# A change to a kernel

A Trainium2 kernel in raw Bass. Each change is traced through the code before it is run; then its result is given, and at the end why.

## The inputs

From the reference program:

~~~python
kernel_name = 'mk_flamingo_gated_d2_seqx_r8_11a623'
~~~

The reference program's inputs, by name, type and shape:

~~~text
x: float32 [16, 128, 128]
ctx_1024: float32 [16, 128, 128]
g_xattn: float32 [2]
g_ffn: float32 [2]
L0_xattn_Wq: float32 [128, 128]
L0_xattn_bq: float32 [128]
L0_xattn_Wk: float32 [128, 128]
L0_xattn_bk: float32 [128]
L0_xattn_Wv: float32 [128, 128]
L0_xattn_bv: float32 [128]
L0_xattn_Wo: float32 [128, 128]
L0_xattn_bo: float32 [128]
L0_ffn_router_w: float32 [128, 8]
L0_ffn_router_b: float32 [8]
L0_ffn_w1: float32 [8, 128, 1024]
L0_ffn_w2: float32 [8, 512, 128]
L1_xattn_w_q: float32 [128, 128]
L1_xattn_w_k: float32 [128, 128]
L1_xattn_w_v: float32 [128, 128]
L1_xattn_w_o: float32 [128, 128]
L1_ffn_W1: float32 [8, 128, 512]
L1_ffn_b1: float32 [8, 512]
L1_ffn_W2: float32 [8, 512, 128]
L1_ffn_b2: float32 [8, 128]
~~~

## The kernel

This version passes the check below. Parts that the changes do not touch are left out, as marked.

~~~python
import numpy as np
import concourse.bass as bass
from concourse import mybir
from contextlib import ExitStack
class Chain:
    def __init__(self, eng, sem):
        self.eng, self.sem, self.k = eng, sem, 0
    def link(self, ins):
        ins.then_inc(self.sem, 1)
        self.k += 1
        self.eng.wait_ge(self.sem, self.k)
def wait(eng, sem, count):
    if count > 0:
        eng.wait_ge(sem, count)
FFN = (512, 512)
def build(nc, A, out):
# ... lines 17 to 19 left out
    NB, T, D = A["x"].shape
    H, HD = 16, 8
    NE = A["rw"].shape[1]
# ... lines 23 to 25 left out
    G, GB = 4, NB // 4
    GT = GB * T
    NTOK = NB * T
    KD = NTOK // T - 1
    K = NE + KD
    KP = K + 1
    TT = NTOK // T
    NI = 2 * TT + NE - 1
    NJ = NI + 1
    BLOCK = 8
    R = 4
    RW = 2 * R
    XR, AHEAD, FIRST = 8, 6, 4
    EPS = 1e-5
# ... lines 40 to 45 stand in the diff
    ROWS = 4
    ONES = 1.0019378662109375
# ... lines 48 to 54 stand in the diff
    def sem(name):
        return ctx.enter_context(nc.semaphore(name))
    def bc(ap, at, n):
        shape = list(ap.shape)
        return ap.unsqueeze(at).broadcast_to(shape[:at] + [n] + shape[at:])
    def scratch(name, shape, dt=f32):
        return nc.dram_tensor(name, shape, dt, kind="Internal").ap()
    with ctx:
# ... lines 63 to 65 left out
        rows_d = {k: scratch(f"rows_{k}_d", (NTOK, 2 * D)) for k in "bd"}
        back_d = scratch("back_d", (NTOK + K * T, D))
        b2pair_d = scratch("b2pair_d", (NE, D))
        bank = [ctx.enter_context(nc.psum_tensor(f"bank{i}", [128, 512], f32)) for i in range(4)]
        pairA = ctx.enter_context(nc.psum_tensor("pairA", [128, 2, 512], f32))
        pairB = ctx.enter_context(nc.psum_tensor("pairB", [128, 2, 512], f32))
# ... lines 72 to 76 left out
        before = sb("before", [128, 128], bf16)
# ... lines 78 to 80 left out
        iota_e = sb("iota_e", [128, NE])
        iota_tile = sb("iota_tile", [1, KD])
        first_of = sb("first_of", [128, NE])
        iota_p = sb("iota_p", [128, T])
        iota_pb = sb("iota_pb", [128, T], bf16)
        place_b = sb("place_b", [128, NB], bf16)
        part = sb("part", [128, 1])
        spare = sb("spare", [128, KP])
# ... lines 89 to 94 stand in the diff
        wq0, wk0, wv0, wo0 = (sb(n, [128, 128]) for n in ("wq0", "wk0", "wv0", "wo0"))
        wq1, wk1, wv1, wo1 = (sb(n, [128, 128]) for n in ("wq1", "wk1", "wv1", "wo1"))
        bqk = sb("bqk", [1, 2, 128])
        bo_row = sb("bo_row", [1, 128])
        bv_col = sb("bv_col", [128, 1])
        rw = sb("rw", [128, NE])
        rb = sb("rb", [128, NE])
        len_row = sb("len_row", [1, 128])
        b2a = sb("b2a", [NE, D])
        b2b = sb("b2b", [NE, D])
        x = sb("x", [128, NB, D])
        xn = sb("xn", [128, NB, D])
        ctx_s = sb("ctx_s", [128, NB, D])
        big = sb("big", [128, NB, 128])
        ctxT = sb("ctxT", [128, NTOK])
        vals = sb("vals", [128, NB, D])
# ... lines 111 to 125 left out
        an = sb("an", [128, D])
# ... lines 127 to 144 left out
        logit = sb("logit", [128, NB, NE])
        lw = sb("lw", [128, 3, NB, NE])
        oh = sb("oh", [128, NB, NE])
        ohb = sb("ohb", [128, NB + 1, NE], bf16)
        r16 = sb("r16", [128, 8, NB])
# ... lines 150 to 156 left out
        ohk = sb("ohk", [128, NB, 3, KP], bf16)
# ... lines 158 to 161 left out
        inv = sb("inv", [128, 4, KP])
        inv_i = sb("inv_i", [128, 2, KP], i32)
# ... lines 164 to 181 left out
        S = {}
        def s(name):
            if name not in S:
                S[name] = sem("s_" + name)
            return S[name]
        PE, DV, AC, SP, PO = [], [], [], [], []
        ch = {}
        def chain(eng, name):
            if name not in ch:
                ch[name] = Chain(eng, s("chain_" + name))
            return ch[name]
# ... lines 193 to 196 left out
        def rstd(eng, c, nth, lo=0, hi=NB):
            me, mo, ve, vo = (st[:, lo:hi, k] for k in (1, 4, 2, 5))
            diff, total, var, y, t, u, mean, nmr = (lnv[:, k, lo:hi] for k in range(8))
            eng.tensor_tensor(diff, me, mo, ALU.subtract)
            eng.tensor_tensor(total, me, mo, ALU.add)
            c.link(eng.tensor_tensor(var, ve, vo, ALU.add))
            eng.tensor_scalar(mean, total, 0.5, None, ALU.mult)
            c.link(eng.tensor_tensor(t, diff, diff, ALU.mult))
            c.link(eng.scalar_tensor_tensor(u, t, D / 4.0, var, ALU.mult, ALU.add))
            c.link(eng.tensor_scalar(var, u, VSCALE / D, VSCALE * EPS, ALU.mult, ALU.add))
            c.link(eng.tensor_scalar(lni[:, lo:hi], var.bitcast(i32), 1, None, ALU.logical_shift_right))
            c.link(eng.tensor_scalar(y.bitcast(i32), lni[:, lo:hi], -1.0, float(GUESS - 2 ** 31), ALU.mult, ALU.add))
            c.link(eng.tensor_tensor(t, y, y, ALU.mult))
            c.link(eng.tensor_tensor(u, t, var, ALU.mult))
            c.link(eng.scalar_tensor_tensor(y, u, -K2, y, ALU.add, ALU.mult))
            c.link(eng.tensor_tensor(t, y, y, ALU.mult))
            c.link(eng.tensor_tensor(u, t, var, ALU.mult))
            c.link(eng.scalar_tensor_tensor(t, u, -10.0 / (3.0 * K1 ** 2), u, ALU.add, ALU.mult))
            c.link(eng.scalar_tensor_tensor(y, t, 5.0 / K1 ** 4, y, ALU.add, ALU.mult))
            eng.scalar_tensor_tensor(nmr, mean, -1.0, y, ALU.mult, ALU.mult).then_inc(s("rstd"), 1)
            eng.wait_ge(s("rstd"), nth)
        def spread(eng, c, lo, hi):
            me, mo, ve, vo = (st[:, lo:hi, k] for k in (1, 4, 2, 5))
            less, diff, total, var, u, mean = (lnv[:, k, lo:hi] for k in (0, 1, 2, 4, 5, 6))
            eng.tensor_tensor(diff, me, mo, ALU.subtract)
            eng.tensor_tensor(total, me, mo, ALU.add)
            c.link(eng.scalar_tensor_tensor(var, ve, D * EPS, vo, ALU.add, ALU.add))
            eng.tensor_scalar(mean, total, 0.5, None, ALU.mult)
            eng.tensor_scalar(less, total, -0.5, None, ALU.mult)
            c.link(eng.scalar_tensor_tensor(u, diff, 0.25, diff, ALU.mult, ALU.mult))
            eng.scalar_tensor_tensor(var, var, 1.0 / D, u, ALU.mult, ALU.add).then_inc(s("spread"), 1)
        def root(eng, nth, lo, hi):
            eng.wait_ge(s("spread"), nth)
# ... lines 230 to 236 stand in the diff
            return eng.activation(xn[:, b, :], x[:, b, :], ACT.Identity, bias=NMR[:, b:b + 1], scale=RSTD[:, b:b + 1])
        xn_made = {name: 0 for name in "DAP"}
        def normalise(nth, who, own=True):
            before_ = dict(xn_made)
            for queue, name, one in ((DV, "D", norm_dve), (AC, "A", norm_act), (PO, "P", norm_dve)):
                mine = [j for j in range(GB) if who[j] == name]
                if not mine:
                    continue
                xn_made[name] += G
                def run(eng, mine=mine, name=name, one=one):
                    eng.wait_ge(s("rstd"), nth)
                    for g in range(G):
                        for j in mine:
                            i = one(eng, g * GB + j)
                        i.then_inc(s(f"xn{name}"), 1)
                if own or name != "D":
                    queue.append(run)
            def ready(eng, g):
                for name in sorted(set(who)):
                    eng.wait_ge(s(f"xn{name}"), before_[name] + g + 1)
            return ready
        def warm(eng, bank_, n):
            for _ in range(n):
                eng.matmul(bank_, onesb[:, :], fill_b[:, :], start=True, stop=True)
        def load_x(eng, g):
            eng.dma_start(x[:, g * GB:(g + 1) * GB, :], A["x"][g * GB:(g + 1) * GB].rearrange("b t d -> t b d")).then_inc(s(f"x_in{g}"), 16)
        def loads_sp(eng):
            for g in range(G // 2):
                load_x(eng, g)
            for n, t in (("wv0", wv0), ("wo0", wo0), ("wq0", wq0), ("wk0", wk0)):
                eng.dma_start(t[:, :], A[n]).then_inc(s("w0"), 16)
            eng.dma_start(bqk[:, 0, :], A["bq"]).then_inc(s("w0"), 16)
            eng.dma_start(bqk[:, 1, :], A["bk"]).then_inc(s("w0"), 16)
            eng.dma_start(bo_row[:, :], A["bo"]).then_inc(s("w0"), 16)
            eng.dma_start(bv_col[:, :], A["bv"]).then_inc(s("w0"), 16)
            for n, t in (("wk1", wk1), ("wv1", wv1), ("wq1", wq1), ("wo1", wo1)):
                eng.dma_start(t[:, :], A[n]).then_inc(s("w1"), 16)
            eng.dma_start(rw[:, :], A["rw"]).then_inc(s("w1"), 16)
            eng.dma_start(rb[:, :], A["rb"].broadcast_to((128, NE))).then_inc(s("w1"), 16)
            eng.dma_start(b2a[:, :], A["b2"]).then_inc(s("w1"), 16)
            eng.dma_start(b2b[0:NE - 1, :], A["b2"][1:NE, :]).then_inc(s("w1"), 16)
            eng.dma_start(b2b[NE - 1:NE, :], A["b2"][0:1, :]).then_inc(s("w1"), 16)
# ... lines 279 to 284 left out
        first_weights(A["wts0"], range(3))
        def loads_act(eng):
            for g in range(G // 2, G):
                load_x(eng, g)
            eng.dma_start(gates[:, :], A["gates"].broadcast_to((128, 4))).then_inc(s("gates"), 16)
            for g in range(G):
                eng.dma_start(ctx_s[:, g * GB:(g + 1) * GB, :], A["ctx"][g * GB:(g + 1) * GB].rearrange("b t d -> t b d")).then_inc(s(f"ctx{g}"), 16)
            eng.wait_ge(s("gates"), 16)
            eng.activation(tg[:, :], gates[:, :], ACT.Tanh).then_inc(s("tg"), 1)
        AC.append(loads_act)
        def consts(eng):
# ... lines 296 to 299 left out
            eng.affine_select(out=ident[:, :], in_=ident[:, :], compare_op=ALU.not_equal, fill=1.0,
                              base=0, pattern=[[-1, 128]], channel_multiplier=1).then_inc(s("first_consts"), 1)
# ... lines 302 to 305 left out
            eng.memset(len_row[:, :], float(T))
            eng.wait_ge(s("c0"), 2)
            eng.affine_select(out=onehot_b[:, :, :], in_=onehot_b[:, :, :], compare_op=ALU.not_equal, fill=1.0,
                              base=0, pattern=[[1, NB], [-1, NB]], channel_multiplier=0).then_inc(s("first_consts"), 1)
            eng.memset(before[:, :], 1.0)
            eng.iota(iota_e[:, :], pattern=[[1, NE]], base=0, channel_multiplier=0, allow_small_or_imprecise_dtypes=True)
            eng.iota(iota_tile[:, :], pattern=[[1, KD]], base=0, channel_multiplier=0, allow_small_or_imprecise_dtypes=True)
            eng.iota(first_of[:, :], pattern=[[-T, NE]], base=T * (NE - 1), channel_multiplier=0, allow_small_or_imprecise_dtypes=True)
            eng.iota(iota_p[:, :], pattern=[[1, T]], base=0, channel_multiplier=0, allow_small_or_imprecise_dtypes=True)
            eng.iota(iota_pb[:, :], pattern=[[1, T]], base=0, channel_multiplier=0, allow_small_or_imprecise_dtypes=True)
            eng.iota(part[:, :], pattern=[[0, 1]], base=0, channel_multiplier=1, allow_small_or_imprecise_dtypes=True)
            eng.iota(spare[:, :], pattern=[[T, KP]], base=NTOK, channel_multiplier=1, allow_small_or_imprecise_dtypes=True)
# ... lines 318 to 323 stand in the diff
            eng.wait_ge(s("c0"), 3)
            eng.affine_select(out=two_of[:, 1:2], in_=two_of[:, 1:2], compare_op=ALU.not_equal, fill=1000.0,
                              base=1 - TT, pattern=[[0, 1]], channel_multiplier=1)
            eng.affine_select(out=before[:, :], in_=before[:, :], compare_op=ALU.is_gt, fill=0.0,
                              base=0, pattern=[[1, 128]], channel_multiplier=-1)
# ... lines 329 to 344 left out
        PO.append(consts)
        def a_stats(eng):
            c = chain(eng, "dve")
            for b in range(NB):
                if b % GB == 0:
                    eng.wait_ge(s(f"x_in{b // GB}"), 16)
                i = stats(eng, slice(b, b + 1))
            c.link(i)
            rstd(eng, c, RSTD_A)
        DV.append(a_stats)
        def a_weights(eng):
            eng.wait_ge(s("first_consts"), 3)
            eng.tensor_tensor(ohr[:, :, :], onehot_b[:, :, :], bc(RSTD, 2, NB), ALU.mult).then_inc(s("ohr"), 1)
        DV.append(a_weights)
        def a_csum(eng):
            for g in range(G):
                eng.wait_ge(s("ctxT"), g + 1)
# ... lines 362 to 365 left out
        def a_pe(eng):
# ... lines 367 to 369 left out
            for g in range(G):
                eng.wait_ge(s(f"ctx{g}"), 16)
                if g >= 2:
                    eng.wait_ge(s("ctxT"), g - 1)
# ... lines 374 to 393 left out
            eng.wait_ge(s("ctxT"), G)
# ... lines 395 to 401 left out
        def a_act(eng):
            for g in range(G):
                eng.wait_ge(s("ctxTp"), g + 1)
                eng.activation(ctxT[:, g * GT:(g + 1) * GT], bank[g % 2], ACT.Copy).then_inc(s("ctxT"), 1)
            eng.wait_ge(s("a_products"), XSUM)
            eng.activation(sums[:, :], bank[4][0:NB, 0:D], ACT.Copy).then_inc(s("sums"), 1)
# ... lines 408 to 411 left out
            eng.activation(bvo[:, :], bank[3][:, 128:256], ACT.Copy, scale=tg[:, 0:1]).then_inc(s("wvo"), 1)
            eng.wait_ge(s("a_products"), SUMST)
            eng.activation(sumsT[:, 0, :], bank[5][:, 0:NB], ACT.Copy).then_inc(s("sumsT"), 1)
            eng.activation(wo1[:, :], wo1[:, :], ACT.Copy, scale=tg[:, 1:2])
            for g in range(G):
# ... lines 417 to 420 left out
                eng.activation(parts[:, g, 0, :], bank[g], ACT.Copy).then_inc(s("k1"), 1)
# ... lines 422 to 437 left out
        def a_pool(eng):
            eng.wait_ge(s("wvo"), 1)
            eng.wait_ge(s("a_products"), XSUM)
            eng.tensor_tensor(x[:, :, :], x[:, :, :], bc(bvo[:, :], 1, NB), ALU.add).then_inc(s("xb"), 1)
        PO.append(a_pool)
        def a_sp(eng):
# ... lines 444 to 447 left out
            for g in range(G):
                eng.dma_start(big[:, g * GB:(g + 1) * GB, :], src[:, g * GB:(g + 1) * GB, :]).then_inc(s(f"ctx{g}"), 16)
        SP.append(a_sp)
        first_weights(A["wts0"], range(3, NE))
        def k_act(eng):
            for g in range(G):
                eng.wait_ge(s("kr1"), g + 1)
                eng.activation(parts[:, g, 1, :], res[:, g % 2, :], ACT.Copy).then_inc(s("k2"), 1)
        AC.append(k_act)
        def k_dve(eng):
            def rest(g):
                eng.wait_ge(s("k2"), g + 1)
                eng.tensor_tensor(parts[:, g, 2, :], res[:, g % 2, :], parts[:, g, 1, :], ALU.subtract).then_inc(s("kp"), 1)
            for g in range(G):
# ... lines 462 to 465 left out
                eng.tensor_tensor(res[:, g % 2, :], bank[g], parts[:, g, 0, :], ALU.subtract).then_inc(s("kr1"), 1)
            rest(G - 2)
            rest(G - 1)
        DV.append(k_dve)
        def k_sp(eng):
            for g in range(G):
# ... lines 472 to 477 left out
        def ctxmix_pe(eng):
            def mixed(g):
# ... lines 480 to 482 left out
                for j in range(GB):
                    i = eng.matmul(bank[6 + g % 2][:, j * D:(j + 1) * D], gt[:, g % 2, j * T:(j + 1) * T], wvo[:, :], start=True, stop=True)
                i.then_inc(s("mix"), 1)
            for g in range(G):
# ... lines 487 to 489 left out
                for j in range(GB):
                    b = g * GB + j
                    i = eng.matmul(bank[4 + g % 2][:, j * T:(j + 1) * T], ctx_s[:, b, :], big[:, b, :], start=True, stop=True)
# ... lines 493 to 495 left out
            mixed(G - 1)
        PE.append(ctxmix_pe)
        def ctxmix_act(eng):
            for g in range(G):
                eng.wait_ge(s("gtp"), g + 1)
                if g >= 2:
# ... lines 502 to 507 stand in the diff
                eng.wait_ge(s("mix"), g + 1)
                v = x[:, g * GB:(g + 1) * GB, :].rearrange("p b d -> p (b d)")
                eng.tensor_tensor(v, bank[6 + g % 2], v, ALU.add).then_inc(s("x1"), 1)
# ... lines 511 to 517 stand in the diff
                for deco, steps in ((block.tensor, PE), (block.vector, DV), (block.scalar, AC), (block.sync, SP), (block.gpsimd, PO)):
                    def body(eng, steps=steps):
                        for f in steps:
                            f(eng)
                    deco(body)
        def nearest(eng, c, dst, src):
            c.link(eng.tensor_scalar(dst, src, ROUND, -ROUND, ALU.add, ALU.add))
# ... lines 525 to 548 stand in the diff
        def x1_out(eng):
            for g in range(G):
                eng.wait_ge(s("x1"), g + 1)
                row_out(eng, "b", g, 1, x)
        SP.append(x1_out)
        def rank_pe(nth):
            def pe(eng):
                eng.wait_ge(s("oh"), nth)
                eng.matmul(bank[3][:, 0:(NB + 1) * NE], before[:, :], ohb[:, :, :].rearrange("p b e -> p (b e)"), start=True, stop=False)
                for b in range(NB):
                    i = eng.matmul(bank[3][:, (b + 1) * NE:(NB + 1) * NE].rearrange("p (b e) -> p b e", e=NE), onesb[:, :],
                                   bc(ohb[:, b, :], 1, NB - b), start=False, stop=(b == NB - 1))
                if nth == 2:
                    eng.wait_ge(s("less"), 1)
                    eng.matmul(bank[2][:, 0:NE], onesb[:, :], less_s[:, 1:1 + NE], start=True, stop=True)
                    i = eng.matmul(bank[3][:, 0:NB * NE].rearrange("p (b e) -> p b e", e=NE), onesb[:, :],
                                   bc(less_s[:, 0:NE], 1, NB), start=False, stop=True, skip_group_check=True)
                i.then_inc(s("rank"), 1)
            PE.append(pe)
        def xn_out(tag, xn_ready):
            def sp(eng):
                for g in range(G):
                    xn_ready(eng, g)
                    row_out(eng, tag, g, 0, xn)
# ... lines 573 to 579 stand in the diff
                floor_div(eng, c, cnt[:, 0, :], cnt[:, 1, :], bank[3][:, NB * NE:(NB + 1) * NE], T, T - 1)
                c.link(eng.tensor_scalar(pre[:, 0, 4:4 + NE], cnt[:, 0, :], -1.0, 0.0, ALU.add, ALU.max))
                for n, d in enumerate((1, 2, 4)):
                    c.link(eng.tensor_tensor(pre[:, n + 1, 4:4 + NE], pre[:, n, 4:4 + NE], pre[:, n, 4 - d:4 + NE - d], ALU.add))
# ... lines 584 to 609 stand in the diff
                eng.tensor_copy(te_i[:, 1, :], te_r[:, 2, :]).then_inc(s("te"), 1)
                c.link(eng.tensor_scalar(inv[:, 1, :], inv[:, 0, :], -1.0, 1.0, ALU.mult, ALU.add))
                c.link(eng.tensor_tensor(inv[:, 2, :], inv[:, 1, :], spare[:, :], ALU.mult))
                eng.tensor_tensor(inv_i[:, 1, :], inv[:, 3, :], inv[:, 2, :], ALU.add).then_inc(s("scatter"), 1)
            DV.append(dve)
            def act(eng):
                eng.wait_ge(s("tile"), 1)
                eng.activation(ohk[:, :, 1, :], ohk[:, :, 0, :], ACT.Copy, scale=part[:, 0:1]).then_inc(s("hotk"), 1)
            AC.append(act)
            def pe2(eng):
                eng.wait_ge(s("hotk"), 1)
                eng.wait_ge(s("hotb"), 1)
                for b in range(NB):
                    if b % (NB // 2) == 0:
                        eng.wait_ge(s("hot"), 1 + b // (NB // 2))
                    i = eng.matmul(bank[4][:, 0:3 * KP], ohp[:, b, :], ohk[:, b, :, :].rearrange("p a k -> p (a k)"),
                                   start=(b == 0), stop=(b == NB - 1))
                i.then_inc(s("inv"), 1)
                warm(eng, bank[5], WARM[3])
            PE.append(pe2)
            xn_out("b", xn_ready)
        def route_d(xn_ready):
# ... lines 632 to 634 left out
            base, crossed, first, back = of_tile[:, 0:2], of_tile[:, 2:4], of_tile[:, 4:5], of_tile[:, 5:6]
            expert, wrap, away, low, gate = (job[:, k, :] for k in range(5))
            at_tile, at_back, segTp, of_job = bank[3][0:1, 0:NJ], bank[3][0:1, 64:64 + NJ], bank[3][0:TT, 128:128 + T], bank[3][:, 256:256 + NJ]
            def dve(eng):
                c = chain(eng, "dve")
                eng.wait_ge(s("rank"), 2)
                rank = bank[3][:, 0:NB * NE].rearrange("p (b e) -> p b e", e=NE)
                c.link(eng.tensor_tensor(lw[:, 2, :, :], rank, oh[:, :, :], ALU.mult))
                slot, q, tile = (r16[:, k, :] for k in (0, 6, 7))
                c.link(eng.reduce_sum(slot, lw[:, 2, :, :], AX))
                floor_div(eng, c, tile, q, slot, T)
                eng.tensor_tensor(ohk[:, :, 0, 0:KT], bc(iota_p[:, 0:KT], 1, NB), bc(tile, 2, KT), ALU.is_equal).then_inc(s("tile"), 1)
                eng.scalar_tensor_tensor(place_b[:, :], tile, -float(T), slot, ALU.mult, ALU.add).then_inc(s("tile"), 1)
                eng.wait_ge(s("tile"), 3)
                eng.tensor_tensor(ohk[:, :, 2, 0:KT], ohk[:, :, 0, 0:KT], bc(iota_pb[:, 0:NB], 2, KT), ALU.mult).then_inc(s("hotb"), 1)
                eng.wait_ge(s("tile"), 4)
                for half in (slice(0, NB // 2), slice(NB // 2, NB)):
                    eng.tensor_tensor(ohp[:, half, :], bc(iota_pb[:, :], 1, NB // 2), bc(place_b[:, half], 2, T), ALU.is_equal).then_inc(s("hot"), 1)
# ... lines 653 to 658 left out
                eng.wait_ge(s("inv"), 2)
                c.link(eng.tensor_copy(inv[:, 0:2, 0:KT], bank[4][:, 0:2 * KT].rearrange("p (a k) -> p a k", a=2)))
                eng.scalar_tensor_tensor(inv_i[:, 0, 0:KT], inv[:, 1, 0:KT], float(T), inv[:, 0, 0:KT], ALU.mult, ALU.add).then_inc(s("gather"), 1)
# ... lines 662 to 668 left out
                eng.tensor_tensor(begun[:, 2, :], begun[:, 0, :], begun[:, 1, :], ALU.subtract).then_inc(s("job_made"), 1)
# ... lines 670 to 679 left out
                eng.tensor_scalar(segT[:, :], segTp, back, None, ALU.subtract).then_inc(s("job_made"), 1)
# ... lines 681 to 686 left out
            def act(eng):
                eng.wait_ge(s("tile"), 3)
                eng.activation(ohk[:, :, 1, 0:KT], ohk[:, :, 0, 0:KT], ACT.Copy, scale=part[:, 0:1]).then_inc(s("hotk"), 1)
            AC.append(act)
            def pe2(eng):
                eng.wait_ge(s("hotk"), 2)
                eng.wait_ge(s("hotb"), 2)
                for b in range(NB):
                    if b % (NB // 2) == 0:
                        eng.wait_ge(s("hot"), 3 + b // (NB // 2))
                    i = eng.matmul(bank[4][:, 0:2 * KT].rearrange("p (a k) -> p a k", a=2), ohp[:, b, :], ohk[:, b, 1:3, 0:KT],
                                   start=(b == 0), stop=(b == NB - 1))
                i.then_inc(s("inv"), 1)
                warm(eng, bank[5], WARM[7])
# ... lines 701 to 703 left out
                warm(eng, bank[5], WARM[8])
# ... lines 705 to 708 left out
                warm(eng, bank[5], WARM[9])
            PE.append(pe2)
# ... lines 711 to 714 left out
                self.k, self.r, self.turn = k, k % R, k // R
                self.x, self.first, self.last, self.bank = k % XR, k == 0, k == K - 1, k % 2
            def plus(self, d):
                return Tile(self.k + d)
        def tiles(step):
            def run(eng):
# ... lines 721 to 728 stand in the diff
                eng.wait_ge(s("xbT"), g + 1)
                for b in range(g * GB, (g + 1) * GB):
                    i = eng.matmul(bank[6][:, b * NE:(b + 1) * NE], big[:, b, :], rw[:, :], start=True, stop=True)
                return i
            for g in range(G):
                ready_b(eng, g)
                if g >= 2:
                    eng.wait_ge(s("xbT"), g - 1)
                for j in range(GB):
                    i = eng.transpose(bank[g % 2][:, j * T:(j + 1) * T], xn[:, g * GB + j, :], ident[:, :])
                i.then_inc(s("xbTp"), 1)
                if g >= 1:
                    logits(g - 1)
# ... lines 742 to 752 stand in the diff
        def b_dve(eng):
            c = chain(eng, "dve")
            eng.wait_ge(s("logit"), 1)
            c.link(eng.tensor_tensor(logit[:, :, :], bank[6][:, 0:NB * NE].rearrange("p (b e) -> p b e", e=NE), bc(rb[:, :], 1, NB), ALU.add))
            c.link(eng.reduce_max(r16[:, 1, :], logit[:, :, :], AX))
            eng.tensor_tensor(lw[:, 0, :, :], logit[:, :, :], bc(r16[:, 1, :], 2, NE), ALU.subtract).then_inc(s("shifted"), 1)
            eng.wait_ge(s("consts"), 1)
# ... lines 760 to 768 stand in the diff
            eng.tensor_scalar(maxp[:, :], r16[:, 5, :], tg[:, 2:3], None, ALU.mult).then_inc(s("maxp"), 1)
        DV.append(b_dve)
        route_b(ready_b)
        SP.append(k_sp)
        def experts_b(wts, meanwhile):
# ... lines 774 to 781 left out
            def fetch(eng, slot, e):
                eng.dma_start(wring[:, slot, 0:W0], wts[e].rearrange("a p w -> (a p) w")).then_inc(w_in[slot], 16)
            def weights(eng, t):
# ... lines 785 to 788 left out
                slot, use = ring(t)
                e = eng.value_load(te_i[0:1, 0, t.k - NE:t.k - NE + 1], min_val=0, max_val=NE - 1)
                wait(eng, n["yp"], t.k - RW + 1)
                fetch(eng, slot, ds(e, 1))
            SP.append(tiles(weights))
            SP.append(meanwhile)
            def turn_over(eng, t):
                wait(eng, n["xT"], t.k)
                wait(eng, *row_in(t))
                eng.transpose(bank[0][:, 0:T], xt[:, t.x, 0:D], ident[:, :]).then_inc(n["xTp"], 1)
            def up(eng, t):
                slot, use = ring(t)
                wait(eng, n["xT"], t.k + 1)
                wait(eng, n["act"], t.k - 1)
                wait(eng, w_in[slot], (use + 1) * 16)
                P = (pairA, pairB)[t.bank]
# ... lines 805 to 809 left out
            def down(eng, t):
                slot, use = ring(t)
# ... lines 812 to 874 left out
            def gather(eng, t):
                wait(eng, n["y"], t.k - XR + 1)
                eng.indirect_dma_start(out=xt[:, t.x, :], out_offset=None, in_=rows_d["b"],
                                       in_offset=bass.IndirectOffsetOnAxis(ap=inv_i[:, 0, t.k:t.k + 1], axis=0)).then_inc(xt_in[t.x], 16)
# ... lines 879 to 892 left out
            def pool(eng):
                eng.wait_ge(s("gather"), 1)
                eng.wait_ge(s("rows_b"), 16 * 2 * G)
# ... lines 896 to 906 left out
            def sp_back(eng):
# ... lines 908 to 910 left out
                for g in range(G):
                    eng.dma_start(x[:, g * GB:(g + 1) * GB, :], v[:, g * GB:(g + 1) * GB, :]).then_inc(s(f"x_in{g}"), 16)
            SP.append(sp_back)
        def experts_d(wts, gate):
# ... lines 915 to 927 left out
            def job_block(engine, row, k):
                _, values = nc.values_load_multi_w_load_instructions(
# ... lines 930 to 943 left out
            def turn_over(eng, t):
                wait(eng, n["xT"], t - 1)
                wait(eng, *row_in(t))
                eng.transpose(bank[0][:, t % 2 * T:(t % 2 + 1) * T], xs[:, t, 0:D], ident[:, :]).then_inc(n["xTp"], 1)
            def up(eng, i, tau):
# ... lines 949 to 952 left out
                P = (pairA, pairB)[i % 2]
# ... lines 954 to 1003 left out
            def add_job(eng, i, tau):
# ... lines 1005 to 1008 left out
                eng.scalar_tensor_tensor(kept, bank[1 + i % 2][:, 0:D], gate[:, i:i + 1], kept, ALU.mult, ALU.add).then_inc(n["y"], 1)
            def add_b2(eng, t):
                wait(eng, n["y"], last_job(t) - 1)
                wait(eng, b2_in[t % R], 16 * (t // R + 1))
                eng.tensor_tensor(xs[:, t, D:2 * D], xs[:, t, D:2 * D], b2r[:, t % R, :], ALU.add).then_inc(s("xb2"), 1)
# ... lines 1014 to 1030 left out
            def gather(eng, t):
                eng.indirect_dma_start(out=xs[:, t, :], out_offset=None, in_=rows_d["d"],
                                       in_offset=bass.IndirectOffsetOnAxis(ap=inv_i[:, 0, t:t + 1], axis=0)).then_inc(xt_in[t % XR], 16)
# ... lines 1034 to 1036 left out
            def scatter(eng, t):
                wait(eng, n["y"], last_job(t) + 1)
                wait(eng, s("xb2"), t + 1)
                eng.indirect_dma_start(out=out.rearrange("b t d -> (b t) d"), out_offset=bass.IndirectOffsetOnAxis(ap=inv_i[:, 0, t:t + 1], axis=0),
                                       in_=xs[:, t, D:2 * D], in_offset=None).then_inc(s("y_out_d"), 16)
            def pool(eng):
                eng.wait_ge(s("gather"), 2)
                eng.wait_ge(s("rows_d"), 16 * 2 * G)
# ... lines 1045 to 1063 left out
        def load_ones(eng, slot):
            eng.dma_start(kslot[slot][SK:SM, :, :], kslot[0][SK:SM, :, :]).then_inc(s("ones"), 16)
# ... lines 1066 to 1076 left out
        def early_keys(eng):
            eng.wait_ge(s("kparts_d"), 16 * 4 * G)
# ... lines 1079 to 1090 left out
        def ready_c(eng, k):
            eng.wait_ge(s("xnA"), xn_before["A"] + (1, 2, 4, 8, 12)[k])
            if k < 3:
                eng.wait_ge(s("xnD"), xn_before["D"] + (1, 2, 4)[k])
# ... lines 1095 to 1100 left out
        def q_transposes(eng, k):
# ... lines 1102 to 1108 left out
            for j in range(n):
                i = eng.transpose(t_bank(k)[:, j * T:(j + 1) * T], xn[:, b + j, :], ident[:, :])
            i.then_inc(s("xcTp"), 1)
        def q_product(eng, k):
# ... lines 1113 to 1116 left out
            eng.matmul(p_bank(k)[:, 0:n * T], wq1[:, :], big[:, b:b + n, :].rearrange("p b t -> p (b t)"), start=True, stop=True)\
               .then_inc(s("qproj"), 1)
        def q_copy(eng, k):
            b, n = CHUNKS[k]
            eng.wait_ge(s("xcTp"), k + 1)
            eng.activation(big[:, b:b + n, :].rearrange("p b t -> p (b t)"), t_bank(k)[:, 0:n * T], ACT.Copy).then_inc(s("xcT"), 1)
        def q_first(eng, k):
            g, mine, w = cols(k)
            eng.wait_ge(s("qproj"), k + 1)
            eng.activation(parts[:, g, 0, mine], p_bank(k)[:, 0:w], ACT.Copy, scale=QS).then_inc(s("q1"), 1)
        def q_rest(eng, k):
# ... lines 1128 to 1131 left out
            eng.scalar_tensor_tensor(res[:, k % 2, 0:w], p_bank(k)[:, 0:w], QS, parts[:, g, 0, mine], ALU.mult, ALU.subtract)\
               .then_inc(s("qr1"), 1)
        def q_second_pool(eng, k):
            g, mine, w = cols(k)
            eng.wait_ge(s("qr1"), k + 1)
            eng.tensor_copy(parts[:, g, 1, mine], res[:, k % 2, 0:w]).then_inc(s("q2"), 1)
        def q_third(eng, k):
# ... lines 1139 to 1146 stand in the diff
            warm(eng, bank[7], WARM[10])
            q_transposes(eng, 2)
            warm(eng, bank[7], WARM[11])
            q_product(eng, 2)
            warm(eng, bank[7], WARM[5])
        PE.append(q_pe)
        def normal(eng, *batches):
            for b in batches:
                norm_act(eng, b).then_inc(s("xnA"), 1)
        def q_act(eng):
            eng.activation(gt[:, 0, 0:1], zeros[:, 0:1], ACT.Exp)
            eng.wait_ge(s("rstd"), RSTD_C0)
            normal(eng, 1, 3)
            for k in range(FIRST_CHUNKS):
                q_copy(eng, k)
                q_first(eng, k)
            eng.wait_ge(s("rstd"), RSTD_C1)
            normal(eng, 6, 7)
            q_copy(eng, 2)
            q_first(eng, 2)
# ... lines 1167 to 1177 stand in the diff
            def take(g):
                eng.wait_ge(s(f"x_in{g}"), 32)
                for j in range(GB):
                    i = stats(eng, slice(g * GB + j, g * GB + j + 1))
                return i
# ... lines 1183 to 1189 stand in the diff
            q_rest(eng, 0)
# ... lines 1191 to 1197 stand in the diff
            c.link(take(3))
            spread(eng, c, 2 * GB, NB)
            q_rest(eng, 2)
            q_third(eng, 2)
        DV.append(q_dve)
        LAG, OPEN = 11, 4
# ... lines 1204 to 1270 left out
        def x3_out(eng):
            for g in range(G):
                eng.wait_ge(s("x3"), (g + 1) * GB)
# ... lines 1274 to 1284 left out
        def c_pe(eng):
# ... lines 1286 to 1290 left out
            def step(eng, at):
# ... lines 1292 to 1302 left out
                if at.on(4):
# ... lines 1304 to 1308 left out
                    if at.unit(4) > NU - OPEN:
                        eng.wait_ge(s("P"), at.unit(4) - 1)
                    else:
                        wait(eng, s("P"), at.unit(4))
# ... lines 1313 to 1315 left out
                if at.on(5):
                    u = at.half(5)
                    wait(eng, s("P"), at.unit(4))
# ... lines 1319 to 1352 left out
                if at.u % 2 == 0 and at.on(10):
                    wait(eng, s("anT"), at.batch(8))
                    eng.matmul(bank[3][:, T:T + D], anT[:, :], wo1[:, :], start=True, stop=True).then_inc(s("proj"), 1)
            units(step)(eng)
        PE.append(c_pe)
        def c_act(eng):
            def step(eng, at):
                if at.u in FIRST_AT:
                    q_first(eng, FIRST_AT[at.u])
                if at.u % 2 == 1 and at.on(7):
                    wait(eng, s("O"), at.unit(5))
                    wait(eng, s("oT"), at.batch(7))
                    eng.activation(osb[:, :], bank[1][:, 0:2 * T], ACT.Copy).then_inc(s("osb"), 1)
                if at.on(4):
                    wait(eng, s("ST"), at.unit(3))
                    wait(eng, s("O"), at.unit(5))
                    eng.activation(prob[:, at.half(4), :, :].rearrange("p h t -> p (h t)"), turned_in(at.unit(4))[:, :, :].rearrange("p a t -> p (a t)"), ACT.Exp)\
                       .then_inc(s("P"), 1)
                if at.on(1):
                    wait(eng, s("mT"), at.unit(0))
                    wait(eng, s(f"mrow_in{at.unit(1) % ROWS}"), 16 * (at.unit(1) // ROWS))
                    eng.activation(mrow[:, at.unit(1) % ROWS, :], mTp, ACT.Copy).then_inc(s("mrow"), 1)
# ... lines 1375 to 1378 left out
                if at.u % 2 == 1 and at.on(9):
                    wait(eng, s("anTp"), at.batch(7))
                    wait(eng, s("proj"), at.batch(9))
                    eng.activation(anT[:, :], bank[3][:, 0:T], ACT.Copy).then_inc(s("anT"), 1)
            units(step)(eng)
        AC.append(c_act)
        def c_dve(eng):
            def step(eng, at):
# ... lines 1387 to 1402 left out
                if at.u % 2 == 0 and at.on(10):
                    wait(eng, s("proj"), at.batch(8))
                    xb = x[:, at.batch(10):at.batch(10) + 1, :].rearrange("p a d -> p (a d)")
                    eng.tensor_tensor(xb, bank[3][:, T:T + D], xb, ALU.add).then_inc(s("x3"), 1)
# ... lines 1407 to 1411 left out
        def c_pool(eng):
            c = chain(eng, "pool")
            eng.wait_ge(s("v"), G)
            def step(eng, at):
                if at.u in SECOND_POOL_AT:
                    q_second_pool(eng, SECOND_POOL_AT[at.u])
                if at.on(0):
# ... lines 1419 to 1426 left out
                    eng.tensor_tensor(mp[:, 2, :], rest, mp[:, 1, :], ALU.subtract).then_inc(s("mparts"), 1)
# ... lines 1428 to 1441 left out
        def d_dve(eng):
# ... lines 1443 to 1456 left out
            eng.tensor_tensor(ohb[:, 0:NB, :], bc(iota_e[:, :], 1, NB), bc(d_, 2, NE), ALU.is_equal).then_inc(s("oh"), 1)
# ... lines 1458 to 1461 left out
            for g in range(G):
                norm_dve(eng, g * GB + GB - 1).then_inc(s("xnD"), 1)
# ... lines 1464 to 1499 left out
~~~

## The check

Each version is built for the chip and then run in the instruction-level simulator with its race detector on. The run must end, and the outputs must be finite and agree with the reference within bounds. A version can fail by a data race, a semaphore race, a deadlock, NaN or inf, wrong values, a read of memory that it has not written, or a refusal by the build. The simulator fills memory that was never written with NaN and refuses most reads of bytes that still belong to an earlier tile.

## Change 1, to the kernel above

~~~diff
--- before.py
+++ after.py
@@ -40,6 +40,7 @@
     GUESS, K1, K2 = 0x5F1FFFF9, 0.703952253, 2.38924456
     VSCALE = (0.375 * K1 ** 5) ** -2
     ROUND = 1.5 * 2.0 ** 23
+    MIDDLE = (T - 1) / 2
     PARTS = 3
     SK = PARTS * PARTS * HD
     SM = SK + PARTS
@@ -48,7 +49,8 @@
     HU = H // 2
     NU = 2 * NB
     VW = 16
-    WARM = (20, 22, 30, 10, 44, 12, 3, 3, 2, 4, 6, 2)
+    WARM = (20, 22, 18, 10, 18, 12, 3, 3, 2, 4, 6, 2)
+    V_WARM = (20,)
     ctx = ExitStack()
     def sb(name, shape, dt=f32):
         return ctx.enter_context(nc.sbuf_tensor(name, shape, dt))
@@ -89,6 +91,7 @@
         edge = sb("edge", [128, 2])
         two_of = sb("two_of", [128, 2])
         slot_of = sb("slot_of", [128, TT])
+        tile_at = sb("tile_at", [128, KP])
         gates = sb("gates", [128, 4])
         tg = sb("tg", [128, 4])
         half_gate = sb("half_gate", [128, 1])
@@ -230,7 +233,10 @@
             eng.tensor_tensor(lnv[:, 3, lo:hi], lnv[:, 4, lo:hi], neg_half[:, lo:hi], ALU.pow).then_inc(s("root"), 1)
             eng.wait_ge(s("root"), nth)
             eng.tensor_tensor(lnv[:, 7, lo:hi], lnv[:, 0, lo:hi], lnv[:, 3, lo:hi], ALU.mult).then_inc(s("rstd"), 1)
-        RSTD_A, RSTD_B, RSTD_C0, RSTD_C1, RSTD_C, RSTD_D = 1, 2, 3, 4, 5, 6
+        RSTD_A = 1
+        ROOT_B, RSTD_B = (1, 2, 3), (2, 3, 4)
+        ROOT_C, (RSTD_C0, RSTD_C1, RSTD_C) = (4, 5, 6), (5, 6, 7)
+        RSTD_D = 8
         def norm_dve(eng, b):
             return eng.tensor_scalar(xn[:, b, :], x[:, b, :], MEAN[:, b:b + 1], RSTD[:, b:b + 1], ALU.subtract, ALU.mult)
         def norm_act(eng, b):
@@ -318,6 +324,7 @@
             eng.iota(edge[:, :], pattern=[[T, 2]], base=0, channel_multiplier=T, allow_small_or_imprecise_dtypes=True)
             eng.iota(two_of[:, :], pattern=[[2, 2]], base=0, channel_multiplier=2, allow_small_or_imprecise_dtypes=True)
             eng.iota(slot_of[:, :], pattern=[[T, TT]], base=0, channel_multiplier=1, allow_small_or_imprecise_dtypes=True)
+            eng.iota(tile_at[:, :], pattern=[[T, KP]], base=0, channel_multiplier=0, allow_small_or_imprecise_dtypes=True)
             eng.memset(ohb[:, :, :], 0.0)
             eng.memset(pre[:, :, :], 0.0)
             eng.memset(band[:, :], 0.0).then_inc(s("c0"), 1)
@@ -502,6 +509,7 @@
                     eng.wait_ge(s("mix"), g - 1)
                 eng.activation(gt[:, g % 2, :], bank[4 + g % 2], ACT.Copy).then_inc(s("gt"), 1)
         AC.append(ctxmix_act)
+        SPREADS = ((0, 2 * GB), (2 * GB, 3 * GB), (3 * GB, NB))
         def ctxmix_dve(eng):
             eng.wait_ge(s("xb"), 1)
             for g in range(G):
@@ -511,7 +519,10 @@
                 eng.wait_ge(s("x1"), g + 1)
                 for j in range(GB):
                     i = stats(eng, slice(g * GB + j, g * GB + j + 1))
-            chain(eng, "dve").link(i)
+                if g >= 1:
+                    c = chain(eng, "dve")
+                    c.link(i)
+                    spread(eng, c, *SPREADS[g - 1])
         DV.append(ctxmix_dve)
         def emit():
             with nc.Block() as block:
@@ -525,24 +536,17 @@
         def floor_div(eng, c, dst, tmp, src, n, more=0):
             c.link(eng.tensor_scalar(tmp, src, 1.0 / n, (more + 0.5) / n - 0.5, ALU.mult, ALU.add))
             nearest(eng, c, dst, tmp)
-        def values():
-            def v_pe(eng):
-                for g in range(G):
-                    eng.wait_ge(s("xbT"), G)
-                    if g >= 2:
-                        eng.wait_ge(s("v"), g - 1)
-                    for j in range(GB):
-                        i = eng.matmul(bank[g % 2][:, j * 128:(j + 1) * 128], ctxT[:, g * GT + j * T:g * GT + (j + 1) * T], wv1[:, :],
-                                       start=True, stop=True)
-                    i.then_inc(s("vproj"), 1)
-                eng.wait_ge(s("v"), G)
-            PE.append(v_pe)
-            def v_act(eng):
-                for g in range(G):
-                    eng.wait_ge(s("vproj"), g + 1)
-                    eng.activation(vals[:, g * GB:(g + 1) * GB, :],
-                                   bank[g % 2].rearrange("p (b d) -> p b d", b=GB), ACT.Copy).then_inc(s("v"), 1)
-            AC.append(v_act)
+        def v_pe(eng):
+            for g in range(G):
+                for j in range(GB):
+                    i = eng.matmul(bank[3 + g][:, j * 128:(j + 1) * 128], ctxT[:, g * GT + j * T:g * GT + (j + 1) * T], wv1[:, :],
+                                   start=True, stop=True)
+                i.then_inc(s("vproj"), 1)
+        def v_act(eng):
+            for g in range(G):
+                eng.wait_ge(s("vproj"), g + 1)
+                eng.activation(vals[:, g * GB:(g + 1) * GB, :],
+                               bank[3 + g].rearrange("p (b d) -> p b d", b=GB), ACT.Copy).then_inc(s("v"), 1)
         def row_out(eng, tag, g, half, src):
             v = rows_d[tag].rearrange("(b t) (w d) -> w t b d", t=T, w=2)[half]
             eng.dma_start(v[:, g * GB:(g + 1) * GB, :], src[:, g * GB:(g + 1) * GB, :]).then_inc(s("rows_" + tag), 16)
@@ -573,7 +577,7 @@
             SP.append(sp)
         def route_b(xn_ready):
             rank_pe(1)
-            values()
+            PE.append(lambda eng: warm(eng, bank[5], V_WARM[0]))
             def dve(eng):
                 c = chain(eng, "dve")
                 eng.wait_ge(s("rank"), 1)
@@ -584,26 +588,26 @@
                 rank = bank[3][:, 0:NB * NE].rearrange("p (b e) -> p b e", e=NE)
                 c.link(eng.scalar_tensor_tensor(cnt[:, 2, :], pre[:, 3, 3:3 + NE], float(T), first_of[:, :], ALU.mult, ALU.add))
                 c.link(eng.scalar_tensor_tensor(lw[:, 0, :, :], rank, float(T), bc(cnt[:, 2, :], 1, NB), ALU.is_ge, ALU.mult))
-                c.link(eng.tensor_tensor(lw[:, 1, :, :], rank, lw[:, 0, :, :], ALU.add))
+                c.link(eng.scalar_tensor_tensor(lw[:, 1, :, :], rank, NE * T - MIDDLE, lw[:, 0, :, :], ALU.add, ALU.add))
                 c.link(eng.tensor_tensor(lw[:, 2, :, :], lw[:, 1, :, :], oh[:, :, :], ALU.mult))
                 c.link(eng.reduce_sum(r16[:, 6, :], lw[:, 2, :, :], AX))
-                c.link(eng.scalar_tensor_tensor(r16[:, 0, :], r16[:, 3, :], float(T), r16[:, 6, :], ALU.mult, ALU.add))
-                slot, q, tile = (r16[:, k, :] for k in (0, 6, 7))
-                floor_div(eng, c, tile, q, slot, T)
-                eng.tensor_tensor(ohk[:, :, 0, :], bc(iota_p[:, 0:KP], 1, NB), bc(tile, 2, KP), ALU.is_equal).then_inc(s("tile"), 1)
-                eng.scalar_tensor_tensor(place_b[:, :], tile, -float(T), slot, ALU.mult, ALU.add).then_inc(s("tile"), 1)
+                slot, start = (r16[:, k, :] for k in (0, 7))
+                c.link(eng.scalar_tensor_tensor(slot, r16[:, 2, :], float(T), r16[:, 6, :], ALU.mult, ALU.add))
+                c.link(eng.tensor_scalar(start, slot, T * ROUND, -T * ROUND, ALU.add, ALU.add))
+                eng.tensor_tensor(ohk[:, :, 0, :], bc(tile_at[:, :], 1, NB), bc(start, 2, KP), ALU.is_equal).then_inc(s("tile"), 1)
+                eng.scalar_tensor_tensor(place_b[:, :], slot, MIDDLE, start, ALU.add, ALU.subtract).then_inc(s("tile"), 1)
                 eng.wait_ge(s("tile"), 1)
                 eng.tensor_tensor(ohk[:, :, 2, :], ohk[:, :, 0, :], bc(iota_pb[:, 0:NB], 2, KP), ALU.mult).then_inc(s("hotb"), 1)
                 eng.wait_ge(s("tile"), 2)
                 for half in (slice(0, NB // 2), slice(NB // 2, NB)):
                     eng.tensor_tensor(ohp[:, half, :], bc(iota_pb[:, :], 1, NB // 2), bc(place_b[:, half], 2, T), ALU.is_equal).then_inc(s("hot"), 1)
+                eng.wait_ge(s("inv"), 1)
+                c.link(eng.tensor_copy(inv[:, 0:2, :], bank[4][:, 0:2 * KP].rearrange("p (a k) -> p a k", a=2)))
+                eng.scalar_tensor_tensor(inv_i[:, 0, :], bank[4][:, 2 * KP:3 * KP], float(T), inv[:, 1, :], ALU.mult, ALU.add).then_inc(s("gather"), 1)
+                eng.scalar_tensor_tensor(inv[:, 3, :], bank[4][:, 2 * KP:3 * KP], float(T), inv[:, 1, :], ALU.mult, ALU.add)
                 c.link(eng.tensor_tensor(te_f[:, :, :], bc(pre[0:1, 3, 4:4 + NE], 1, KD), bc(iota_tile[:, :], 2, NE), ALU.is_le))
                 c.link(eng.reduce_sum(te_r[:, 0, :], te_f[:, :, :], AX))
                 c.link(eng.tensor_scalar(te_r[:, 1, :], te_r[:, 0, :], float(NE - 1), None, ALU.min))
-                eng.wait_ge(s("inv"), 1)
-                c.link(eng.tensor_copy(inv[:, 0:3, :], bank[4][:, 0:3 * KP].rearrange("p (a k) -> p a k", a=3)))
-                c.link(eng.scalar_tensor_tensor(inv[:, 3, :], inv[:, 2, :], float(T), inv[:, 1, :], ALU.mult, ALU.add))
-                eng.tensor_copy(inv_i[:, 0, :], inv[:, 3, :]).then_inc(s("gather"), 1)
                 c.link(eng.tensor_scalar(te_r[:, 0, :], te_r[:, 1, :], float(NE - 1), -float(NE), ALU.is_ge, ALU.mult))
                 c.link(eng.scalar_tensor_tensor(te_r[:, 2, :], te_r[:, 1, :], 1.0, te_r[:, 0, :], ALU.add, ALU.add))
                 eng.tensor_copy(te_i[:, 0, :], te_r[:, 1, :])
@@ -721,8 +725,31 @@
                 for k in range(K):
                     step(eng, Tile(k))
             return run
-        DV.append(lambda eng: rstd(eng, chain(eng, "dve"), RSTD_B))
-        ready_b = normalise(RSTD_B, "DDDA")
+        NORM_B = ("AAPP", "AAPP", "AADD", "ADDD")
+        xn_b = dict(xn_made)
+        for name in xn_made:
+            xn_made[name] += "".join(NORM_B).count(name)
+        def normal_b(eng, name, one, g):
+            eng.wait_ge(s("rstd"), RSTD_B[max(g - 1, 0)])
+            for j in range(GB):
+                if NORM_B[g][j] == name:
+                    one(eng, g * GB + j).then_inc(s(f"xn{name}"), 1)
+        def ready_b(eng, g):
+            for name in "ADP":
+                done = "".join(NORM_B[:g + 1]).count(name)
+                if done:
+                    eng.wait_ge(s(f"xn{name}"), xn_b[name] + done)
+        def norms_pool(eng):
+            root(eng, ROOT_B[0], *SPREADS[0])
+            for g in range(2):
+                normal_b(eng, "P", norm_dve, g)
+            root(eng, ROOT_B[1], *SPREADS[1])
+            root(eng, ROOT_B[2], *SPREADS[2])
+        PO.append(norms_pool)
+        def norms_dve(eng):
+            for g in range(2, G):
+                normal_b(eng, "D", norm_dve, g)
+        DV.append(norms_dve)
         def b_pe(eng):
             warm(eng, bank[2], WARM[2])
             def logits(g):
@@ -742,11 +769,19 @@
             logits(G - 1).then_inc(s("logit"), 1)
         PE.append(b_pe)
         def b_act(eng):
-            for g in range(G):
+            def copied(g):
                 eng.wait_ge(s("xbTp"), g + 1)
                 eng.wait_ge(s("gtp"), G)
                 eng.activation(big[:, g * GB:(g + 1) * GB, :], bank[g % 2].rearrange("p (b t) -> p b t", b=GB), ACT.Copy)\
                    .then_inc(s("xbT"), 1)
+            normal_b(eng, "A", norm_act, 0)
+            normal_b(eng, "A", norm_act, 1)
+            copied(0)
+            normal_b(eng, "A", norm_act, 2)
+            copied(1)
+            copied(2)
+            normal_b(eng, "A", norm_act, 3)
+            copied(3)
             eng.wait_ge(s("shifted"), 1)
             eng.activation(lw[:, 1, :, :], lw[:, 0, :, :], ACT.Exp).then_inc(s("lexp"), 1)
         AC.append(b_act)
@@ -760,9 +795,8 @@
             c.link(eng.tensor_tensor(oh[:, :, :], logit[:, :, :], bc(r16[:, 1, :], 2, NE), ALU.is_equal))
             c.link(eng.scalar_tensor_tensor(lw[:, 2, :, :], oh[:, :, :], -float(NE), bc(iota_e[:, :], 1, NB), ALU.mult, ALU.add))
             c.link(eng.tensor_reduce(r16[:, 2, :], lw[:, 2, :, :], AX, ALU.min))
-            c.link(eng.tensor_scalar(r16[:, 3, :], r16[:, 2, :], float(NE), None, ALU.add))
-            eng.tensor_tensor(ohb[:, 0:NB, :], bc(iota_e[:, :], 1, NB), bc(r16[:, 3, :], 2, NE), ALU.is_equal).then_inc(s("oh"), 1)
-            c.link(eng.tensor_tensor(oh[:, :, :], bc(iota_e[:, :], 1, NB), bc(r16[:, 3, :], 2, NE), ALU.is_equal))
+            eng.scalar_tensor_tensor(ohb[:, 0:NB, :], bc(iota_e[:, :], 1, NB), -float(NE), bc(r16[:, 2, :], 2, NE), ALU.add, ALU.is_equal).then_inc(s("oh"), 1)
+            c.link(eng.scalar_tensor_tensor(oh[:, :, :], bc(iota_e[:, :], 1, NB), -float(NE), bc(r16[:, 2, :], 2, NE), ALU.add, ALU.is_equal))
             eng.wait_ge(s("lexp"), 1)
             c.link(eng.reduce_sum(r16[:, 4, :], lw[:, 1, :, :], AX))
             c.link(eng.reciprocal(r16[:, 5, :], r16[:, 4, :]))
@@ -1139,8 +1173,11 @@
             g, mine, w = cols(k)
             eng.wait_ge(s("q2"), k + 1)
             eng.tensor_tensor(parts[:, g, 2, mine], res[:, k % 2, 0:w], parts[:, g, 1, mine], ALU.subtract).then_inc(s("qp"), 1)
+        PE.append(v_pe)
+        AC.append(v_act)
         def q_pe(eng):
             warm(eng, bank[7], WARM[4])
+            eng.wait_ge(s("v"), G)
             for k in range(FIRST_CHUNKS):
                 q_transposes(eng, k)
                 q_product(eng, k)
@@ -1167,11 +1204,11 @@
             eng.wait_ge(s("rstd"), RSTD_C)
         AC.append(q_act)
         def q_pool(eng):
-            root(eng, 1, 0, GB)
-            root(eng, 2, GB, 2 * GB)
+            root(eng, ROOT_C[0], 0, GB)
+            root(eng, ROOT_C[1], GB, 2 * GB)
             for k in range(EARLY_CHUNKS):
                 q_second_pool(eng, k)
-            root(eng, 3, 2 * GB, NB)
+            root(eng, ROOT_C[2], 2 * GB, NB)
         PO.append(q_pool)
         def q_dve(eng):
             c = chain(eng, "dve")
@@ -1183,7 +1220,7 @@
             c.link(take(0))
             spread(eng, c, 0, GB)
             c.link(take(1))
-            eng.wait_ge(s("root"), 1)
+            eng.wait_ge(s("root"), ROOT_C[0])
             norm_dve(eng, 0).then_inc(s("xnD"), 1)
             norm_dve(eng, 2).then_inc(s("xnD"), 1)
             spread(eng, c, GB, 2 * GB)
@@ -1191,7 +1228,7 @@
             take(2)
             q_third(eng, 0)
             q_rest(eng, 1)
-            eng.wait_ge(s("root"), 2)
+            eng.wait_ge(s("root"), ROOT_C[1])
             norm_dve(eng, 4).then_inc(s("xnD"), 1)
             norm_dve(eng, 5).then_inc(s("xnD"), 1)
             q_third(eng, 1)
~~~

### Trace

1. The hunks, in order.
   - Constants: `MIDDLE`; new `WARM` counts; `V_WARM`.
   - New SBUF tile `tile_at` [128, KP].
   - `RSTD_*` and `ROOT_*` renumbered (semaphores `root`, `rstd`).
   - A GpSimd `iota` fills `tile_at`.
   - `SPREADS`; `ctxmix_dve` now calls `spread` after g = 1, 2, 3.
   - `v_pe`/`v_act` move after `experts_b`, to banks 3 to 6.
   - `route_b`: a warm on bank 5; slot arithmetic in r16 rows 0, 2, 6, 7; `inv`/`inv_i` reordered.
   - The b normalise is split over ACT, Pool and DVE (`xnA`, `xnP`, `xnD`).
   - `b_act` interleaves copies; `b_dve` drops r16 row 3.
   - `q_pe`, `q_pool` and `q_dve` take new counts.

2. Sizes. `bank[g % 2].rearrange("p (b t) -> p b t", b=GB)` over 512 columns with T = 128 gives GB = 4, and G = 4 gives NB = 16. `SPREADS` is (0,8), (8,12), (12,16). This covers every batch once.

3. Semaphore counts. `rstd`: `a_stats` makes 1, the three b roots 2, 3, 4, the three c roots 5, 6, 7, and D makes 8. `spread`/`root`: b gives 1 to 3, c gives 4 to 6. `q_dve` waits `ROOT_C[0]` = 4 and `ROOT_C[1]` = 5. Pool issues the roots in that order, so each value has one source. The counts agree.

4. Does the new slot arithmetic hold? r16 row 2 is e − NE. `slot` = (e − NE)·T + rank + NE·T − 63.5 + wrap, which is e·T + rank + wrap − 63.5. Adding `T * ROUND` = 1.5·2^30 gives a spacing of 128. For position j in tile k the value is 128k + j − 63.5, with offset between −63.5 and +63.5, so it rounds to 128k. `place_b` = slot + 63.5 − start = j, from 0 to 127. `tile_at` holds T·k, so the equality matches; its iota precedes the `c0` increment on Pool, and DVE waits on `consts`. `oh` compares iota − NE with e − NE: the same one-hot. The values are right.

5. Is `inv_i` right? Columns 2·KP to 3·KP of bank 4 hold the batch and `inv[:, 1]` holds the part, with the copy linked before use. `inv[:, 3]` is read only after several later chain links on DVE. VectorE is strict FIFO, and the later increments follow it. The bank has one PSUM input per instruction. This closes.

6. `v_pe` starts with no wait and writes banks 3 to 6 after `experts_b`. Banks 4 to 7 appear to be the pair tiles, read by ACT and DVE before the last down product can run on their result. Whether bank 3 has a reader in `experts_b` lies in left-out lines. `q_pe` and `c_pool` both wait for `v` at G. No cycle appears, since `v_act` needs only `vproj`.

7. Which order does `b_pe` now get from `ready_b`? Previously `normalise(RSTD_B, "DDDA")` waited for the rstd of all batches, made by DVE after the whole of `ctxmix_dve`. Now `ready_b(eng, 0)` and `ready_b(eng, 1)` wait only for xnA (2, 4) and xnP (2, 4). These need `rstd` at 2, which needs `spread` at 1, issued by DVE after x1 of g = 1. Everything DVE does for g = 2 and g = 3 is behind that point.

8. Are banks 0 and 1 free for the transposes of g = 0 and 1? Their last DVE reader in the key product is `k_dve`, appended before `ctxmix_dve`. FIFO order on DVE and the `spread` to `root` to `rstd` chain place it before the transposes. That pair is ordered.

9. Is bank 6 free for `logits(0)`? `ctxmix_dve` reads `bank[6 + g % 2]` in `eng.tensor_tensor(v, bank[6 + g % 2], v, ALU.add)`: bank 6 for g = 0 and g = 2, over all 512 columns. `logits` writes `bank[6][:, b * NE:(b + 1) * NE]`, starting at column 0. In the loop, `if g >= 1: logits(g - 1)` calls `logits(0)` in trip g = 1, before `ready_b(eng, 2)`. Its only own wait is `xbT` at 1.

10. What feeds `xbT` at 1? ACT runs `normal_b(..., 0)`, `normal_b(..., 1)`, then `copied(0)`, which waits `xbTp` at 1 and `gtp` at 4. Both `normal_b` calls wait `rstd` at 2. Pool likewise performs its P batches before `root(eng, ROOT_B[1], ...)`. No wait on this path names x1 at 3 or `spread` at 2.

11. Can an earlier PE wait supply x1 at 3? `ctxmix_pe` finishes `mixed(3)` into bank 7. Its wait lines are left out, but bank 7's former reader is x1 of g = 1, which asks for x1 at 2. PE may therefore reach `logits(0)` while DVE, after its first `spread`, still has x1 of g = 2 to do: that instruction waits `mix` at 3 and reads bank 6. The Trainium skill's PSUM page says a TensorE write and a VectorE read on one bank and quadrant at once raise a collision, and colliding reads return wrong data. If the logits land first, x1 of batches 8 to 11 is also corrupted in its first columns.

12. Does time close it? The 18 warm matmuls, the Pool root and the ACT copy delay `logits(0)`, so DVE usually gets there first. No semaphore records that order. By `logits(1)`, trip g = 2 has waited on `xnD`, which follows `ctxmix_dve` on DVE, so only `logits(0)` is exposed.

13. Forecast: arithmetic, counts and queues hold. The fault is the lost ordering of bank 6 between DVE's x1 of g = 2 and PE's `logits(0)`; it is an unordered pair on the printed lines whatever the timing, so a race detector should report it first. The remaining doubt is an unseen wait in the three left-out lines of `mixed`.

Verdict before the run: it fails with a data race (chance of passing: 17 in 100).

### Result

The version failed with a data race.

~~~text
PsumBankConflict: PSUM bank conflict (core 0): PE WRITE(pairB) and the earlier DVE READ(pairB) both use PSUM bank 6, partitions 0-31, and nothing orders them: the earlier instruction is DVE instruction #73 and engine PE is only synchronized with DVE instructions through #72.
Prior Instruction I-3301 : DVE TensorTensor wait:S[s_mix]>=3 out=[dt.float32@x_set+1024:[[2048, 128], [1, 512]]] in=[dt.float32@pairB_set:[[1024, 128], [1, 512]], dt.float32@x_set+1024:[[2048, 128], [1, 512]]] op=AluOpType.add  update:S[s_x1]++1
Current Instruction I-230 :  PE Matmult wait:S[s_xbT]>=1 out=[dt.float32@pairB_set:[[1024, 128], [1, 8]]] in=[dt.float32@rw_set:[[8, 128], [1, 8]], dt.float32@big_set:[[2048, 128], [1, 128]]] start_tensor_calc=True stop_tensor_calc=True tile_size=(128, 128) tile_position=(0, 0) 
~~~

## Trying a fix

Steps 9 and 11: PE I-230 is `logits(0)`; DVE I-3301, #73, is x1's third sum, while PE knows only #72. PE needs x1 at 3. Likely the same slip: `inv[:, 3, :]` reads bank 4 after `gather` is signalled; reading it first makes `gather` cover it.

~~~diff
--- before.py
+++ after.py
@@ -604,6 +604,6 @@
                 eng.wait_ge(s("inv"), 1)
                 c.link(eng.tensor_copy(inv[:, 0:2, :], bank[4][:, 0:2 * KP].rearrange("p (a k) -> p a k", a=2)))
+                eng.scalar_tensor_tensor(inv[:, 3, :], bank[4][:, 2 * KP:3 * KP], float(T), inv[:, 1, :], ALU.mult, ALU.add)
                 eng.scalar_tensor_tensor(inv_i[:, 0, :], bank[4][:, 2 * KP:3 * KP], float(T), inv[:, 1, :], ALU.mult, ALU.add).then_inc(s("gather"), 1)
-                eng.scalar_tensor_tensor(inv[:, 3, :], bank[4][:, 2 * KP:3 * KP], float(T), inv[:, 1, :], ALU.mult, ALU.add)
                 c.link(eng.tensor_tensor(te_f[:, :, :], bc(pre[0:1, 3, 4:4 + NE], 1, KD), bc(iota_tile[:, :], 2, NE), ALU.is_le))
                 c.link(eng.reduce_sum(te_r[:, 0, :], te_f[:, :, :], AX))
@@ -755,4 +755,6 @@
             def logits(g):
                 eng.wait_ge(s("xbT"), g + 1)
+                if g == 0:
+                    eng.wait_ge(s("x1"), G - 1)
                 for b in range(g * GB, (g + 1) * GB):
                     i = eng.matmul(bank[6][:, b * NE:(b + 1) * NE], big[:, b, :], rw[:, :], start=True, stop=True)
~~~

The wait for x1 at 3 covers the DVE read #73, the last reader of bank 6 before the logits. It cannot deadlock: that sum needs only `mix` at 3, which PE signals before `b_pe`. The swap leaves both results unchanged. What remains is a second conflict hidden by the first, most likely around banks 3 to 6 in the moved `v_pe`, whose neighbours in `experts_b` are left out. Chance of passing: 77 in 100.

The patched version passed the check.

The run confirms the x1 wait for `logits(0)`; on a chip the patched version was not run. The wait cures the fault and gives up the overlap of `logits(0)` with the x1 sum of g = 2. Calling `logits(0)` after `ready_b(eng, 2)`, which waits on `xnD`, would also serve. The swap in `route_b` rests on a guess at left-out lines of `experts_b`; no run tested it alone, so it is not proven.

## Why change 1 failed

Two engines that use one PSUM bank and quadrant must be ordered, whatever columns they touch: the checker's message applies this rule, and the Trainium skill's PSUM page agrees.

Before the change, `rstd(eng, chain(eng, "dve"), RSTD_B)` ran on DVE after the whole of `ctxmix_dve`, and every normalise waited for it. That wait protected the bank without naming it. On a chip overlap raises `PSUM_COLLISION` and wrong data; whether timing reaches it is not run.

The trace in hindsight. The forecast was right, by the real cause. Steps 9 and 10 decided it.

Step 11 is false in "x1 of batches 8 to 11 is also corrupted in its first columns": the message shows 8 columns per matmul, so the four batches of `logits(0)` fill columns 0 to 31, and batch 8 alone holds columns 0 to 127 of that bank.

Step 12's "DVE usually gets there first" is a guess. The result settles the doubt over the left-out lines of `mixed`: no wait there orders the pair. Step 6 rested on left-out lines for bank 3; the patched version keeps that `v_pe` and passed, so the checker found nothing there.

To carry over. When a change lets work start after an early part of a loop instead of after all of it, list each PSUM bank the later trips still read or write, and the SBUF bytes too. Where the early work on another engine uses such a bank in the same quadrant, or writes bytes that a later trip uses or reads bytes that it writes, a wait must order the two.
